# A change to a kernel

A Trainium2 kernel in raw Bass for eight cores. Each change is traced through the code before it is run; then its result is given, and at the end why.

## The inputs

The reference program's inputs, by name, type and shape, before any split over the cores:

~~~text
x: float32 [32, 64, 256]
ctx_512: float32 [32, 64, 64]
L0_attn_q_w: float32 [256, 256]
L0_attn_q_b: float32 [256]
L0_attn_k_w: float32 [256, 256]
L0_attn_k_b: float32 [256]
L0_attn_v_w: float32 [256, 256]
L0_attn_v_b: float32 [256]
L0_attn_o_w: float32 [256, 256]
L0_attn_o_b: float32 [256]
L0_xattn_q_norm_w: float32 [256]
L0_xattn_k_norm_w: float32 [64]
L0_xattn_w_out: float32 [256, 256]
L0_ffn_Wq: float32 [256, 256]
L0_ffn_Wk: float32 [256, 256]
L0_ffn_Wv: float32 [256, 256]
L0_ffn_Wo: float32 [256, 256]
L0_ffn_w_ln1: float32 [256]
L0_ffn_w_ln2: float32 [256]
L0_ffn_Wr: float32 [8, 256]
L0_ffn_Wg: float32 [8, 512, 256]
L0_ffn_Wu: float32 [8, 512, 256]
L0_ffn_Wd: float32 [8, 256, 512]
L1_attn_w_qkv: float32 [384, 256]
L1_attn_b_qkv: float32 [384]
L1_attn_w_out: float32 [256, 256]
L1_attn_b_out: float32 [256]
L1_xattn_Wq: float32 [2048, 256]
L1_xattn_w_kc_q: float32 [16, 128, 192]
L1_xattn_w_kc_kv: float32 [16, 128, 64]
L1_xattn_W_qr: float32 [16, 192, 64]
L1_xattn_W_kr: float32 [16, 64, 64]
L1_xattn_Wo: float32 [256, 2048]
L1_ffn_weight_up: float32 [1024, 256]
L1_ffn_weight_down: float32 [256, 1024]
L1_ffn_norm_weight: float32 [256]
L1_ffn_gamma: float32 [256]
~~~

## The kernel

This version passes the check below. Parts that the changes do not touch are left out, as marked.

~~~python
from collections import namedtuple
from contextlib import ExitStack
import math
import numpy as np
import concourse.bass as bass
from concourse import mybir
ALU = mybir.AluOpType
ACT = mybir.ActivationFunctionType
AX = mybir.AxisListType
F32 = mybir.dt.float32
BF16 = mybir.dt.bfloat16
F32R = mybir.dt.float32r
U32 = mybir.dt.uint32
CORES = 8
B, S, D = 32 // CORES, 64, 256
DC = 64
P = 128
PAIRS = B // 2
TOK = B * S
KC = D // P
E, I = 8, 512
GT = min(512, TOK)
H1, QC, KV = 16, 192, 64
QH = QC // 2
# ... lines 25 to 51 left out
def shape_tables():
# ... lines 53 to 57 left out
    sin, cos = rope_tables(S, 16, False)
    sign = np.where(np.arange(16) < 8, -1.0, 1.0)
    out["cos16"], out["sin16"] = np.tile(cos, (2, 1)), np.tile(sin * sign, (2, 1))
    out["mask_g4"] = (r[:, None] % 64) // 16 == np.arange(4)
# ... lines 62 to 68 stand in the diff
    out["cos64"], out["sin64"] = np.tile(cos, (2, 1)), np.tile(sin * sign, (2, 1))
    fold = [(0, 0), (1, 0), (1, 1), (2, 1)]
    out["mask_fold"] = np.stack([(t * P + r) // QH == 2 * p + h for t, p in fold for h in range(2)], 1)
# ... lines 72 to 79 left out
    def __init__(self, sem, base=0):
        self.sem, self.base = sem, base
def pipelined(eng, groups, per, stages):
    deepest = max(lag for _, lag in stages)
    for unit in range(groups * per + deepest):
        for stage, lag in stages:
            if 0 <= unit - lag < groups * per:
                stage((unit - lag) // per, (unit - lag) % per)
def wait_done(eng, sem, unit, times=1):
    eng.wait_ge(sem.sem, sem.base + (unit + 1) * times)
def wait_freed(eng, sem, unit, back, times=1):
    if isinstance(unit, int) and unit < back:
        return
    eng.wait_ge(sem.sem, sem.base + (unit + 1 - back) * times)
def least(value, limit):
    return min(value, limit) if isinstance(value, int) else value
def decoder(nc, dram, out):
    with ExitStack() as ctx:
        def sbuf(name, shape, dt=F32):
            return ctx.enter_context(nc.sbuf_tensor(name, shape, dt))
        def signals_of(prefix, names):
            return {n: Signal(ctx.enter_context(nc.semaphore(f"{prefix}_{n}"))) for n in names.split()}
# ... lines 102 to 107 left out
        with nc.sbuf_tensor("XT_r", [P, KC, TOK], F32R) as XT_r:
# ... lines 109 to 111 left out
        with nc.sbuf_tensor("big_r", [P, 16384], F32R) as big_r, nc.sbuf_tensor("mid_r", [P, 12288], F32R) as mid_r:
            with nc.sbuf_tensor("work_r", [P, 9792], F32R) as work_r:
# ... lines 114 to 126 left out
        ps = ctx.enter_context(nc.psum_tensor("ps", [P, 8, 512], F32))
        T, SM = part(tables, TABLES), part(small, SMALL)
# ... lines 129 to 131 left out
        x_parts = big_r[:, 11008:11008 + 2 * KC * TOK].rearrange("p (n k t) -> p n k t", n=2, k=KC)
# ... lines 133 to 139 left out
        kbd = wk.kbd.rearrange("p (b n) -> p b n", b=2)
        vbd = wk.vbd.rearrange("p (b n) -> p b n", b=2)
# ... lines 142 to 146 left out
        xe = wk.xe.rearrange("p (b k t) -> p b k t", b=2, k=KC)
# ... lines 148 to 152 left out
        def stat_cols(slot, j, n=1):
            return stat[:, slot * 64 + j:slot * 64 + j + n]
        def dve_add_residual(L, i, slot, unit, pair, acc, out_ready, acc_times=1):
# ... lines 156 to 182 left out
        def dve_norm_rms(L, unit, slot, to):
            wait_done(nc.vector, L.s.rstd, unit)
            nc.vector.tensor_scalar(to, xn[:, slot].rearrange("p (a c) -> p a c", a=2), stat_cols(slot, 8), stat_cols(slot, 25),
                                    ALU.subtract, ALU.mult).then_inc(L.s.xo.sem, 1)
        def pool_store_x(L, unit, slot, pair):
            wait_done(nc.gpsimd, L.s.y, unit)
            nc.gpsimd.tensor_tensor(X[:, pair, :], X[:, pair, :], xn[:, slot], ALU.add).then_inc(L.s.x_stored.sem, 1)
# ... lines 190 to 193 left out
        def dve_mean_square(L, unit, slot):
            wait_done(nc.vector, L.s.ss, unit)
            nc.vector.tensor_scalar(stat_cols(slot, 13), stat_cols(slot, 12), 1.0 / D, L.rms, ALU.mult,
                                    ALU.add).then_inc(L.s.ms.sem, 1)
        def pool_rms(L, unit, slot):
            wait_done(nc.gpsimd, L.s.ms, unit)
            nc.gpsimd.tensor_tensor(stat_cols(slot, 14), stat_cols(slot, 13), T.negsq, ALU.pow).then_inc(L.s.rr.sem, 1)
# ... lines 201 to 208 stand in the diff
                wait_freed(nc.tensor, L.s.xe, unit, 1)
# ... lines 210 to 243 stand in the diff
        def wait_sublayer(eng, L):
            eng.wait_ge(L.s.x_stored.sem, L.s.x_stored.base + PAIRS)
            if L.transposes:
                wait_done(eng, L.s.xt_stored if L.router else L.s.xe, PAIRS - 1)
# ... lines 248 to 278 left out
        def lin_pe():
# ... lines 280 to 283 left out
            def project(i, k):
# ... lines 285 to 363 left out
        def lin_dve():
# ... lines 365 to 386 left out
            def keep_heads(i, k):
# ... lines 388 to 391 left out
                for b in range(2):
                    ins = dve.tensor_tensor(kvz[:, k, 2 * b:2 * b + 2, :], ps[:, 4 + b, 0:272].rearrange("p (h n) -> p h n", h=2),
                                            mask, ALU.mult)
                ins.then_inc(s.kvz_masked.sem, 1)
            def divide(i, k):
# ... lines 397 to 406 left out
                for h in range(2):
                    rec = lin_rec[:, k, 8 * h:8 * h + 8, None].broadcast_to([P, 8, 16])
                    ins = dve.tensor_tensor(an[:, k, h * P:(h + 1) * P].rearrange("p (n e) -> p n e", n=8),
# ... lines 410 to 426 left out
        def soft(kind, drop, **k):
# ... lines 428 to 435 left out
            if kind == "self0":
                signals["y"] = Signal(soft_sems["own_y"].sem)
# ... lines 438 to 444 stand in the diff
        QUANT = "xw amax gam inv_gam q1 q2 part down own_y"
        def only(names):
            return " ".join(n for n in counted if n not in names.split())
        cross = soft("cross", QUANT + " xn ss ms rr summed k xt_stored x_high qk_psum v_psum xb avT1 routed lg", scale=0.25, rms=1e-5, next_eps=1e-5, xt_scale=SM.ln1, masked=True, v_ahead=None)
# ... lines 449 to 451 left out
        latent = soft("latent", "xn avt x_high rope xq kbd qk_psum v_psum xb ss ms rr xo routed lg xtr xe xt_stored " + QUANT, scale=1.0,
                      next_eps=1e-6, v_ahead=None, transposes=False)
        ffn = soft("ffn", only("xw amax gam inv_gam q1 q2 xo xtr xe scored exped pt0 pt1 ptc0 ptc1 part down o y stats aggr "
                               "eps rstd xn x_stored"), transposes=False)
        qry = named(**signals_of("qry", "q mult add t out"), high=Signal(lin.s.ex.sem, PAIRS), low=Signal(lin.s.qk.sem, PAIRS))
# ... lines 457 to 461 left out
        x_high = sbuf("x_high", [P, KC, TOK], F32R)
        latent_k = sbuf("latent_k", [P, PAIRS, P])
        qts = sbuf("qts", [P, H1 // 2, TOK])
# ... lines 465 to 468 left out
        def score_banks(L, u):
            second = {"cross": ps[:, 5:8:2, :], "self0": ps[:, 6:8, :], "latent": ps[:, 5:8:2, :]}
            return second[L.kind] if u and L.kind in second else ps[:, 0:2, :]
# ... lines 472 to 497 left out
        key_turn = sems("key_turn", "copied cross_psum cross_copied")
# ... lines 499 to 511 left out
        def spread_cross_keys_pool():
            nc.gpsimd.wait_ge(key_turn.cross_copied.sem, 1)
            for p in range(PAIRS):
                dst = kbd[:, p, 0:512].rearrange("p (b g t) -> p b g t", b=2, g=4)
                keys = kT[:, p, 0].rearrange("p (b t) -> p b t", b=2)[:, :, None, :].broadcast_to([P, 2, 4, 64])
                nc.gpsimd.tensor_tensor(dst, keys, T.mask_g4[:, None, :, None].broadcast_to([P, 2, 4, 64]), ALU.mult).then_inc(cross.s.kbd.sem, 1)
        def cross_values_act():
# ... lines 519 to 521 left out
            for p in range(PAIRS):
                for b in range(2):
                    for x in range(2):
                        dst = head_values(cross, p)[64 * x:64 * x + 64, b, :, 16 * x:16 * x + 16]
                        src = ctx_tok[64 * b:64 * b + 64, p, :].rearrange("p (g x d) -> p g x d", g=2, x=2)[:, :, x, :]
                        ins = act.activation(dst, src, ACT.Copy)
# ... lines 528 to 538 left out
        def latent_keys_act():
            nc.scalar.wait_ge(latent.s.qk_t.sem, latent.s.qk_t.base + 1)
            nc.scalar.activation(latent_k[:, :, :], ps[:, 7, 256:512].rearrange("p (b t) -> p b t", b=2), ACT.Copy).then_inc(key_turn.copied.sem, 1)
        def latent_values_act():
            act, s = nc.scalar, latent.s
            act.wait_ge(s.zero.sem, s.zero.base + 1)
            act.wait_ge(fold.kv.sem, 4)
            for p in range(PAIRS):
                for b in range(2):
                    for x in range(2):
                        ins = act.activation(vbd[64 * x:64 * x + 64, p, b * P + 64 * x:b * P + 64 * x + 64],
                                             ctx_tok[64 * b:64 * b + 64, p, :], ACT.Copy)
                ins.then_inc(s.vbd.sem, 1)
        def keep_warm(bank, n):
            for _ in range(n):
                nc.tensor.matmul(ps[:, bank, :], ident_bf[:, :], causal[:, :], start=True, stop=True)
        def soft_pe(L):
            s, pe = L.s, nc.tensor
            def project(i, k):
                u, us, p, slot, a = at(L, i, k)
# ... lines 559 to 564 stand in the diff
                        mm = pe.transpose(ps[:, 6, m * P:(m + 1) * P], xq[:, slot, m * P:(m + 1) * P], T.ident)
# ... lines 566 to 571 stand in the diff
                wq, wkk, nk = (early.f_q, early.f_k, 2) if L.kind == "self0" else (l1a_w.a_q, l1a_w.a_k, 1)
                for w, n, bank, at0 in ((wq, 2, q_bank(L, p), 0), (wkk, nk, k_bank(L, p), 256)):
                    for m in range(n):
                        for kc in range(KC):
# ... lines 576 to 578 left out
            def project_values(i, k):
# ... lines 580 to 585 left out
                wait_freed(pe, s.vbd, p, 1)
                wait_freed(pe, s.xe, p, L.v_ahead + 1)
                if L.router:
                    wait_freed(pe, s.lg, p, L.v_ahead + 2)
                if L.kind == "self1":
                    pe.wait_ge(key_turn.copied.sem, 1)
                for kc in range(KC):
                    mm = pe.matmul(ps[:, 7 if L.kind == "self1" else 5, 256:256 + nv], XT[:, kc, p * P:(p + 1) * P], wv[:, kc * nv:(kc + 1) * nv],
                                   start=kc == 0, stop=kc == 1)
                mm.then_inc(s.v_psum.sem, 1)
# ... lines 596 to 608 stand in the diff
                    for c in range(2):
                        pe.matmul(score_banks(L, u)[:, c, :], ident_bf[:, :], causal[:, :], start=True, stop=True)
                for b in range(2):
                    rb = slice(64 * b, 64 * b + 64)
                    for c in range(2):
                        rc = slice(64 * c, 64 * c + 64)
# ... lines 615 to 624 stand in the diff
                                mm = pe.matmul(score_banks(L, u)[rb, c, a * 256:(a + 1) * 256], qT[rc, slot, a, rb],
                                               kbd[rc, slot, n * 256:(n + 1) * 256], start=False, stop=True,
                                               skip_group_check=True)
                mm.then_inc(s.scored.sem, 1)
            def turn(i, k):
# ... lines 630 to 636 left out
                for half, copied, full in ((0, s.ptc0, s.pt0), (1, s.ptc1, s.pt1)):
                    wait_freed(pe, copied, u, 1)
# ... lines 639 to 659 left out
            def values(i, k):
# ... lines 661 to 667 left out
                for n in range(8):
# ... lines 669 to 672 left out
                    for b in range(2):
                        rb = slice(64 * b, 64 * b + 64)
# ... lines 675 to 677 left out
            def turn_heads(i, k):
                u, us, p, slot, a_unit = at(L, i, k)
                if L.kind != "self1":
                    wait_done(pe, s.subbed, PAIRS - 1)
# ... lines 682 to 689 left out
            def project_out(i, k):
# ... lines 691 to 693 left out
                if L.kind == "latent":
                    if p:
                        wait_freed(pe, s.y, p, 1)
# ... lines 697 to 702 stand in the diff
                    wait_done(pe, s.subbed, PAIRS - 1)
                pairs = {"cross": [(avT[:, us, a], early.x_o, a) for a in range(2)],
# ... lines 705 to 708 left out
                    rhs = o_parts[:, at0[0], at0[1]] if w is None else w[:, at0 * D:(at0 + 1) * D]
                    mm = pe.matmul(ps[:, 7, 0:D], lhs, rhs, start=n == 0, stop=n == len(pairs) - 1)
# ... lines 711 to 718 stand in the diff
            if L.kind == "latent":
                run(pe, L, [(turn, g.turn), (scores, g.scores), (project_out, g.out), (latent_values, g.turn)])
                return
            stages = [(scores, g.scores)] + ([(project, g.project)] if L.kind == "self1" else []) + ([(project_values, g.values_in)] if L.kind != "cross" else [])
            stages += [(turn, g.turn)] + (fold_stage(fold_pe, 0) if L.kind == "self1" else []) + [(turn_heads, g.out)]
            stages += [(values, g.turn), (project_out, g.out)]
            stages += [(turn_x, g.turn_x)] + (fold_stage(fold_pe, 1) if L.kind == "self1" else [(project, g.project)])
            run(pe, L, stages)
        def soft_act(L):
# ... lines 728 to 735 stand in the diff
                    return
                wait_done(act, s.qk_t if L.kind == "cross" else s.qk_psum, p)
                wait_freed(act, s.scored, p, 2, L.upp)
                if L.kind in ("cross", "self0"):
                    act.activation(qT[:, slot], ps[:, q_bank(L, p), 0:256].rearrange("p (a t) -> p a t", a=2),
                                   ACT.Copy).then_inc(s.q.sem, 1)
                else:
                    for m in range(2):
                        ins = act.activation(qT[:, slot, m], ps[:, 6, m * P:(m + 1) * P], ACT.Identity, bias=SM.l1_qb[:, m:m + 1])
                    ins.then_inc(s.q.sem, 1)
                    wait_freed(act, s.kbd, p, 2)
                    act.activation(kT[:, slot, 0], ps[:, 6, 256:384], ACT.Identity, bias=SM.l1_kb).then_inc(s.k.sem, 1)
            def spread_v(i, k):
# ... lines 749 to 755 left out
                for b in range(2):
                    rb = slice(64 * b, 64 * b + 64)
                    for x in range(2):
                        rx = slice(64 * x, 64 * x + 64)
                        dst = head_values(L, slot)[rx, b, :, 16 * x:16 * x + 16].rearrange("p (c a g) d -> p c a g d", c=2, a=2)
                        src = ps[rb, 5, 256:512].rearrange("p (a c g x d) -> p a c g x d", a=2, c=2, g=2, x=2)
                        for c in range(2):
                            ins = act.activation(dst[:, c], src[:, :, c, :, x, :], ACT.Copy)
# ... lines 764 to 779 left out
            def copy_av(i, k):
                u, us, p, slot, a = at(L, i, k)
                if L.kind == "latent":
                    wait_freed(act, s.o, p, 1)
                    act.wait_ge(s.av.sem, s.av.base + 2 * u + 1)
                    act.activation(c_parts[:, 0, 0:4], ps[:, 4, :].rearrange("p (n t) -> p n t", n=4), ACT.Copy).then_inc(s.avT.sem, 1)
                    wait_done(act, s.av, u, 2)
                    act.activation(c_parts[:, 0, 4:8], ps[:, 6, :].rearrange("p (n t) -> p n t", n=4), ACT.Copy).then_inc(s.avT1.sem, 1)
# ... lines 788 to 794 left out
                act.activation(avT[:, us, 0:wide // P], ps[:, bank, 0:wide].rearrange("p (a t) -> p a t", t=P), ACT.Copy).then_inc(s.avT.sem, 1)
# ... lines 796 to 800 left out
            stages += [(copy_pt, g.turn)] + (fold_stage(fold_act, 0) if L.kind == "self1" else [])
            stages += [(copy_av, g.out)] if L.kind != "latent" else []
            stages += [(square, g.out + 1)] if not L.norm else []
# ... lines 804 to 821 stand in the diff
        def soft_dve(L):
            s, dve = L.s, nc.vector
            def bank(u):
                return score_banks(L, u).rearrange("p c (n t) -> p c n t", t=64)
            def top(i, k):
                u, us, p, slot, a = at(L, i, k)
                wait_done(dve, s.scored, u)
                dve.tensor_reduce(scores_max[:, us].rearrange("p (c n) -> p c n", c=2), bank(u), AX.X, ALU.max).then_inc(s.maxed.sem, 1)
            def below_top(i, k):
# ... lines 831 to 833 left out
                dve.tensor_tensor(sd[:, us].rearrange("p (c n t) -> p c n t", c=2, t=64), bank(u),
                                  scores_max[:, us].rearrange("p (c n) -> p c n", c=2)[:, :, :, None].broadcast_to([P, 2, 8, 64]), ALU.subtract).then_inc(s.subbed.sem, 1)
            def inverse_sum(i, k):
                u, us, p, slot, a = at(L, i, k)
                wait_done(dve, s.exped, u)
                dve.tensor_reduce(scores_sum[:, us], sd[:, us].rearrange("p (n t) -> p n t", t=64), AX.X,
                                  ALU.add).then_inc(s.summed.sem, 1)
# ... lines 841 to 846 left out
            def divide_heads(i, k):
# ... lines 848 to 855 left out
                dst = head_out[:, us, 0:16 * d].rearrange("p (m x d) -> p m x d", x=2, d=d)
                dve.tensor_tensor(dst, out_heads[:, :, 0:2 * d].rearrange("p m (x d) -> p m x d", x=2),
                                  inv[:, :, :, None].broadcast_to([P, 8, 2, d]), ALU.mult).then_inc(s.normed.sem, 1)
            def rotate_q(i, k):
# ... lines 860 to 872 left out
                for m in range(2):
                    ins = dve.tensor_tensor(xq[:, slot, m * P:(m + 1) * P].rearrange("p (c g d) -> p c g d", c=2, g=4),
                                            by_tile(xr)[:, m], by_tile(part2)[:, m], ALU.add)
                ins.then_inc(s.xq.sem, 1)
            def spread_k(i, k):
# ... lines 878 to 880 left out
                for m in range(2):
                    dst = kbd[:, slot, m * 512:(m + 1) * 512].rearrange("p (b g t) -> p b g t", b=2, g=4)
# ... lines 883 to 888 stand in the diff
                wait_freed(dve, s.av, u, 1, 2 if L.kind == "latent" else 1)
                dve.tensor_copy(pT[:, 4:8], ps[:, 3, :].rearrange("p (n t) -> p n t", n=4)).then_inc(s.ptc1.sem, 1)
            def spread_v(i, k):
# ... lines 892 to 897 left out
                for b in range(2):
                    rb = slice(64 * b, 64 * b + 64)
                    for x in range(2):
                        rx = slice(64 * x, 64 * x + 64)
                        dst = head_values(L, slot)[rx, b, :, 8 * x:8 * x + 8]
                        src = ps[rb, 7, 256:320].rearrange("p (g x d) -> p g x d", g=4, x=2)[:, :, x, :]
                        bias = SM.l1_vb[rb].rearrange("p (g x d) -> p g x d", g=4, x=2)[:, :, x, :]
                        ins = dve.tensor_tensor(dst, src, bias, ALU.add)
                ins.then_inc(s.vbd.sem, 1)
            def post(step):
                def stage(i, k):
                    u, us, p, slot, a = at(L, i, k)
                    if a == L.upp - 1:
                        step(p, slot)
                return stage
            def add(p, slot):
# ... lines 914 to 949 left out
        def soft_pool(L):
            s, pool = L.s, nc.gpsimd
            if L.kind in ("self0", "self1"):
# ... lines 953 to 958 stand in the diff
                split_low(pool, moe.w_low_pool, 1, 2)
            def load(i, k):
# ... lines 961 to 963 left out
                if L.bias_x:
                    pool.tensor_tensor(X[:, p, :], X[:, p, :], SM.l1_ob, ALU.add).then_inc(s.xb.sem, 1)
            def spread_k(i, k):
# ... lines 967 to 970 left out
                wait_freed(pool, s.scored, p, 2, L.upp)
                heads, mask = (8, T.mask_g8) if L.kind == "self1" else (4, T.mask_g4)
                for m in range(2 if L.kind == "self0" else 1):
                    n = 2 * heads * 64
                    dst = kbd[:, slot, m * n:(m + 1) * n].rearrange("p (b g t) -> p b g t", b=2, g=heads)
                    keys = kT[:, slot, m].rearrange("p (b t) -> p b t", b=2)[:, :, None, :].broadcast_to([P, 2, heads, 64])
                    ins = pool.tensor_tensor(dst, keys, mask[:, None, :, None].broadcast_to([P, 2, heads, 64]), ALU.mult)
                ins.then_inc(s.kbd.sem, 1)
            def post(step):
                def stage(i, k):
                    u, us, p, slot, a = at(L, i, k)
                    if a == L.upp - 1:
                        step(p, slot)
                return stage
            g = L.lags
            stages = [(load, g.scores)] if L.bias_x else []
            if not L.norm:
                stages += [(post(lambda p, slot: pool_rms(L, p, slot)), g.out + 1)]
# ... lines 989 to 995 stand in the diff
            run(pool, L, stages)
        def cross_keys_dve():
# ... lines 998 to 1003 left out
            def step(ins):
                n[0] += 1
                ins.then_inc(s.dve_keys.sem, 1)
# ... lines 1007 to 1010 left out
            dve.tensor_scalar(ss, ss, 1.0 / DC, 1e-5, ALU.mult, ALU.add).then_inc(s.key_ms.sem, 1)
# ... lines 1012 to 1032 left out
        moe = sems("moe", "top idx gap ex one p1 p2 idxf hot hot1 hot2 cw cwe gu silu h h_high h_low w_high w_low w_low_pool down acc")
# ... lines 1034 to 1201 left out
        def split_high_act(e, n):
            nc.scalar.wait_ge((ld.expert0, ld.expert1)[e % 2].sem, 16 * (e // 2) + 16)
            nc.scalar.activation(piece_of(w_parts[e % 2][:, 0], n), piece_of(raw[e % 2], n), ACT.Copy).then_inc(moe.w_high.sem, 1)
        def split_low(eng, done, e, n):
            eng.wait_ge(moe.w_high.sem, PIECES * e + n + 1)
            eng.tensor_tensor(piece_of(w_parts[e % 2][:, 1], n), piece_of(raw[e % 2], n),
                              piece_of(w_parts[e % 2][:, 0], n).bitcast(F32), ALU.subtract).then_inc(done.sem, 1)
# ... lines 1209 to 1224 left out
        norm = named(stats=Signal(moe.top.sem, PAIRS), aggr=Signal(moe.idx.sem, PAIRS), eps=Signal(moe.gap.sem, 1),
                     rstd=Signal(moe.ex.sem, 1), x=Signal(lin.s.an.sem, PAIRS), xtr=Signal(lin.s.atr.sem, PAIRS),
                     xe=Signal(lin.s.anT.sem, PAIRS))
# ... lines 1228 to 1230 left out
        def norm_dve():
# ... lines 1232 to 1238 left out
            dve.tensor_scalar(norm_rstd, norm_moments[:, :, 1], LN_EPS, None, ALU.add).then_inc(norm.eps.sem, 1)
            dve.wait_ge(norm.rstd.sem, norm.rstd.base + 1)
            for p in range(PAIRS):
                dve.tensor_scalar(X[:, p, :], X[:, p, :], norm_moments[:, p, 0:1], norm_rstd[:, p:p + 1], ALU.subtract,
                                  ALU.mult).then_inc(norm.x.sem, 1)
        def norm_pool():
# ... lines 1245 to 1250 stand in the diff
                    for kc in range(KC):
                        at0 = kc * 2 * P + q * P
                        mm = nc.tensor.transpose(ps[:, n, at0:at0 + P], X[:, 2 * n + q, kc * P:(kc + 1) * P], T.ident)
                mm.then_inc(norm.xtr.sem, 1)
        def norm_act():
            for n in range(PAIRS // 2):
                nc.scalar.wait_ge(norm.xtr.sem, norm.xtr.base + n + 1)
                nc.scalar.activation(XT[:, :, 2 * n * P:2 * (n + 1) * P], ps[:, n, :].rearrange("p (k t) -> p k t", k=KC),
                                     ACT.Copy).then_inc(norm.xe.sem, 1)
        fold = named(**signals_of("fold", "psum act dve kv"), low=Signal(lin.s.low.sem, PAIRS),
                     x_high=Signal(lin.s.kb.sem, PAIRS), x_low=Signal(lin.s.vb.sem, PAIRS))
# ... lines 1262 to 1270 left out
        def fold_stage(do, place):
# ... lines 1272 to 1275 left out
            for lag in range(0, len(FOLD_TURNS), 2 * PAIRS):
                def stage(i, k, lag=lag):
                    turn = lag + 2 * PAIRS * i + k
# ... lines 1279 to 1327 left out
        def fold_dve(n):
# ... lines 1329 to 1335 left out
            else:
                parts, full = fold_places(n)
                dve.wait_ge(fold.act.sem, n + 1)
                dve.tensor_tensor(parts[1], full, parts[0].bitcast(F32), ALU.subtract).then_inc(fold.dve.sem, 1)
        def fold_low_pool(n):
            kind, at0 = steps[n]
            if kind == "s":
                nc.gpsimd.wait_ge(fold.act.sem, n + 1)
                nc.gpsimd.tensor_tensor(fold_s[1][:, at0 // 2, at0 % 2], fold_s_full[:, at0 // 2, at0 % 2],
                                        fold_s[0][:, at0 // 2, at0 % 2].bitcast(F32), ALU.subtract).then_inc(fold.low.sem, 1)
        def rotate_kv_dve():
            dve = nc.vector
            t1 = mid[:, 2048:2048 + PAIRS * KV].rearrange("p (t n) -> p t n", t=PAIRS)
            t2 = mid[:, 3072:3072 + PAIRS * KV].rearrange("p (t n) -> p t n", t=PAIRS)
            dve.tensor_tensor(t1, ctx_tok[:, :, :], T.cos64[:, None, :].broadcast_to([P, PAIRS, KV]), ALU.mult).then_inc(fold.kv.sem, 1)
            for x in range(2):
                dst, src = slice(32 * x, 32 * x + 32), slice(32 - 32 * x, 64 - 32 * x)
                dve.tensor_tensor(t2[:, :, dst], ctx_tok[:, :, src], T.sin64[:, None, dst].broadcast_to([P, PAIRS, 32]),
                                  ALU.mult).then_inc(fold.kv.sem, 1)
            dve.wait_ge(fold.kv.sem, 3)
            dve.tensor_tensor(ctx_tok[:, :, :], t1, t2, ALU.add).then_inc(fold.kv.sem, 1)
# ... lines 1357 to 1367 stand in the diff
                for t in range(3):
                    j = 3 * u + t
                    wait_freed(pe, qry.mult, j, 3)
                    for x in range(2):
                        for y, (a, b) in enumerate(PRODUCTS):
                            for kc in range(KC):
                                at0 = x * H1 * QH + (3 * k + t) * P
                                mm = pe.matmul(ps[:, 2 * t + x, 0:GT], fold_q[:, a, kc, at0:at0 + P],
                                               (x_high, XT_r)[b][:, kc, bass.ds(i * GT, GT)], start=y + kc == 0, stop=y + kc == 3)
# ... lines 1377 to 1386 stand in the diff
                        for y, (a, b) in enumerate(PRODUCTS):
                            mm = pe.matmul(ps[:, 6 + pair, 0:GT], fold_s[a][:, k, x, m], rotated[k % 2][:, b, t, x], start=n + y == 0,
                                           stop=n + y == 5)
                    mm.then_inc(qry.t.sem, 1)
            pipelined(pe, TOK // GT, 4, [(make, 0), (to_keys, 1)])
        def wait_rotated_freed(eng, u, t):
            if u >= 2:
                eng.wait_ge(qry.t.sem, 2 * (u - 1) - (1 if t == 0 else 0))
        def query_dve():
            dve = nc.vector
            def low(j):
                u, t = j // 3, j % 3
                wait_rotated_freed(dve, u, t)
                wait_done(dve, qry.high, j)
                dve.tensor_tensor(rotated[u % 2][:, 1, t], turned[:, t, 0::2], rotated[u % 2][:, 0, t].bitcast(F32), ALU.subtract).then_inc(qry.low.sem, 1)
            steps_of_query = 4 * (TOK // GT) * 3
            for j in range(steps_of_query + 2):
                if j < steps_of_query:
                    k, t = j // 3 % 4, j % 3
                    wait_done(dve, qry.q, j)
                    wait_freed(dve, qry.low, j, 3)
                    halves_in = ps[:, 2 * t:2 * t + 2, 0:GT].rearrange("p x (b s) -> p x b s", s=S)
                    for n in range(2):
                        table = rope_q[:, 2 * n:2 * n + 2, t, None, :].broadcast_to([P, 2, GT // S, S])
                        ins = dve.tensor_tensor(turned[:, t, 2 * n:2 * n + 2].rearrange("p x (b s) -> p x b s", s=S), halves_in, table, ALU.mult)
                    ins.then_inc(qry.mult.sem, 1)
                if j >= 2:
                    low(j - 2)
        def query_pool():
            pool = nc.gpsimd
            def combine(i, k):
                u = 4 * i + k
                for t in range(3):
# ... lines 1420 to 1443 stand in the diff
        up_q = sbuf("up_q", [P, KC * HID], BF16)[:, :]
        down_q = sbuf("down_q", [P, HID // P * D], F32R)[:, :]
# ... lines 1446 to 1448 left out
        def ternary_sum_act(n):
            nc.scalar.wait_ge(ld.ffn.sem, 16)
            nc.scalar.activation((up_q, down_q)[n], (fw.up, fw.down)[n], ACT.Abs, accum_out=tst[:, n:n + 1]).then_inc(tern.sums.sem, 1)
# ... lines 1452 to 1622 left out
            sp.dma_start(big[:, 12288:], dram["latent"][:, 12288:]).then_inc(ld.latent_q.sem, 16)
            wait_parts(sp, E - 2)
            sp.dma_start(big[:, 4096:7168], dram["latent"][:, 4096:7168]).then_inc(ld.latent_kq.sem, 16)
            sp.wait_ge(moe.down.sem, PAIRS * E)
            sp.dma_start(big[:, 7168:12288], dram["latent"][:, 7168:12288]).then_inc(ld.latent_o.sem, 16)
            sp.dma_start(big[:, 0:4096], dram["latent"][:, 0:4096]).then_inc(ld.latent_s.sem, 16)
# ... lines 1629 to 1634 left out
        def _(pool):
# ... lines 1636 to 1648 left out
            pool.wait_ge(norm.xe.sem, norm.xe.base + PAIRS // 2)
            soft_pool(grouped)
            wait_sublayer(pool, grouped)
            pool.memset(wk.vbd, 0.0).then_inc(latent.s.zero.sem, 1)
# ... lines 1653 to 1656 left out
        def _(pe):
            lin_pe()
            pe.wait_ge(ld.early.sem, 16)
            pe.wait_ge(setup.causal.sem, 1)
            pe.wait_ge(setup.ident.sem, 1)
# ... lines 1662 to 1677 stand in the diff
        def _(act):
            lin_act()
            soft_act(cross)
# ... lines 1681 to 1690 left out
        @block.vector
        def _(dve):
# ... lines 1693 to 1702 stand in the diff
            moe_dve()
            dve.wait_ge(moe.acc.sem, PAIRS * E)
            norm_dve()
            dve.wait_ge(norm.xe.sem, norm.xe.base + PAIRS // 2)
# ... lines 1707 to 1743 left out
    latent = {"wq": i["L1_xattn_Wq"].reshape(H1, P, D).transpose(1, 0, 2), "wkcq": i["L1_xattn_w_kc_q"].transpose(1, 0, 2),
              "wqr": top64(wqr), "wkr": top64(i["L1_xattn_W_kr"].transpose(2, 0, 1).reshape(KV, -1)),
              "wkckv": i["L1_xattn_w_kc_kv"].transpose(1, 0, 2), "wo": halves(i["L1_xattn_Wo"].T)}
# ... lines 1747 to 1754 left out
    own = slice(core * B, (core + 1) * B)
# ... lines 1756 to 1770 left out
~~~

## The check

Each version is built for the chip and then run in the instruction-level simulator with its race detector on. The run must end, and the outputs must be finite and agree with the reference within bounds. A version can fail by a data race, a semaphore race, a deadlock, NaN or inf, wrong values, a read of memory that it has not written, or a refusal by the build. The simulator fills memory that was never written with NaN and refuses most reads of bytes that still belong to an earlier tile.

## Change 1, to the kernel above

~~~diff
--- before.py
+++ after.py
@@ -62,7 +62,7 @@
     out["mask_g8"] = (r[:, None] % 64) // 8 == np.arange(8)
     sin, cos = rope_tables(S, QC, True)
     rows = (np.arange(3)[None, :] * P + r[:, None]) % QH
-    kinds = [cos[:, :QH], sin[:, :QH], sin[:, QH:], cos[:, QH:]]
+    kinds = [cos[:, :QH], -sin[:, :QH], sin[:, QH:], cos[:, QH:]]
     out["rope_q"] = np.stack([k.T[rows] for k in kinds], 1).reshape(P, -1)
     sin, cos = rope_tables(S, KV, True)
     sign = np.where(np.arange(KV) < KV // 2, -1.0, 1.0)
@@ -201,8 +201,8 @@
         def dve_scale_rms(L, unit, slot):
             wait_done(nc.vector, L.s.rr, unit)
             nc.vector.tensor_scalar(xo[:, slot], xn[:, slot], stat_cols(slot, 14), None, ALU.mult).then_inc(L.s.xo.sem, 1)
-        def xt_bank(L, p):
-            return {"cross": 2, "self0": (5, 3)[p], "self1": 6}[L.kind]
+        def xt_bank(L, p, kc):
+            return (4, (3, 5)[kc])[p] if L.kind == "self0" else 2 if L.kind == "cross" else p
         def pe_transpose_x(L, unit, slot):
             wait_done(nc.tensor, L.s.xo if L.rms else L.s.x_stored, unit)
             if not L.router:
@@ -210,34 +210,37 @@
             if L.v_ahead is not None:
                 nc.tensor.wait_ge(L.s.vbd.sem, L.s.vbd.base + least(unit + 1 + L.v_ahead, PAIRS))
             if L.kind == "self1":
-                wait_freed(nc.tensor, fold.x_low, unit, 1)
+                wait_done(nc.tensor, L.s.subbed, 2 * PAIRS - 1)
             src = xo[:, slot] if L.rms else X[:, unit, :]
             for kc in range(KC):
-                mm = nc.tensor.transpose(ps[:, xt_bank(L, unit), kc * P:(kc + 1) * P], src[:, kc * P:(kc + 1) * P], T.ident)
+                mm = nc.tensor.transpose(ps[:, xt_bank(L, unit, kc), kc * P:(kc + 1) * P], src[:, kc * P:(kc + 1) * P], T.ident)
             mm.then_inc(L.s.xtr.sem, 1)
         def act_copy_xt(L, unit, slot):
             wait_done(nc.scalar, L.s.xtr, unit)
             for kc in range(KC):
                 scale = L.xt_scale[:, kc:kc + 1] if L.xt_scale is not None else 1.0
                 dst = x_parts[:, 0, kc, unit * P:(unit + 1) * P] if L.router else x_high[:, kc, unit * P:(unit + 1) * P] if L.kind == "self1" else XT[:, kc, bass.ds(unit * P, P)]
-                a = nc.scalar.activation(dst, ps[:, xt_bank(L, unit), kc * P:(kc + 1) * P], ACT.Copy, scale=scale)
-            a.then_inc((L.s.x_high if L.router else L.s.xe).sem, 1)
+                a = nc.scalar.activation(dst, ps[:, xt_bank(L, unit, kc), kc * P:(kc + 1) * P], ACT.Copy, scale=scale)
+                if L.router:
+                    a.then_inc(L.s.x_high.sem, 1)
+            if not L.router:
+                a.then_inc(L.s.xe.sem, 1)
         def act_copy_router_xt(L, unit):
             wait_done(nc.scalar, L.s.xt_stored, unit)
             for kc in range(KC):
-                a = nc.scalar.activation(xe[:, unit, kc, :], ps[:, xt_bank(L, unit), kc * P:(kc + 1) * P], ACT.Copy,
+                a = nc.scalar.activation(xe[:, unit, kc, :], ps[:, xt_bank(L, unit, kc), kc * P:(kc + 1) * P], ACT.Copy,
                                          scale=L.xt_scale[:, kc:kc + 1])
             a.then_inc(L.s.xe.sem, 1)
         def dve_low_x(L, unit, slot):
             wait_done(nc.vector, L.s.xe, unit)
             own = slice(unit * P, (unit + 1) * P)
-            nc.vector.tensor_tensor(XT_r[:, :, own], ps[:, 6, 0:KC * P].rearrange("p (k t) -> p k t", k=KC),
+            nc.vector.tensor_tensor(XT_r[:, :, own], ps[:, unit, 0:KC * P].rearrange("p (k t) -> p k t", k=KC),
                                     x_high[:, :, own].bitcast(F32), ALU.subtract).then_inc(fold.x_low.sem, 1)
         def dve_store_low_xt(L, unit):
-            wait_done(nc.vector, L.s.x_high, unit)
             for kc in range(KC):
+                nc.vector.wait_ge(L.s.x_high.sem, L.s.x_high.base + KC * unit + kc + 1)
                 own = slice(unit * P, (unit + 1) * P)
-                ins = nc.vector.scalar_tensor_tensor(out=x_parts[:, 1, kc, own], in0=ps[:, xt_bank(L, unit), kc * P:(kc + 1) * P],
+                ins = nc.vector.scalar_tensor_tensor(out=x_parts[:, 1, kc, own], in0=ps[:, xt_bank(L, unit, kc), kc * P:(kc + 1) * P],
                                                      scalar=L.xt_scale[:, kc:kc + 1], in1=x_parts[:, 0, kc, own].bitcast(F32),
                                                      op0=ALU.mult, op1=ALU.subtract)
             ins.then_inc(L.s.xt_stored.sem, 1)
@@ -438,7 +441,7 @@
             project = 1 if kind == "cross" else 0
             n = project + (1 if kind == "latent" else 2)
             turn = n + (2 if kind == "latent" else 1)
-            turn_x = turn + 3
+            turn_x = turn + (2 if kind == "self1" else 3)
             lags = named(project=project, scores=n, values_in=n, turn=turn, out=turn + 1, turn_x=turn_x, route=turn_x + 1)
             return named(**{**dict(lags=lags, kind=kind, upp=1, bias_x=False, norm=True, rms=None, transposes=True, router=False,
                                    xt_scale=None, v_ahead=3, masked=False, twice=False, next_eps=None, s=named(**signals)), **k})
@@ -559,6 +562,7 @@
                 if a:
                     return
                 if L.kind == "cross":
+                    keep_warm(5, 2 if p else 18)
                     wait_done(pe, s.xq, p)
                     wait_freed(pe, s.q, p, 1)
                     for m in range(2):
@@ -566,6 +570,9 @@
                     mm.then_inc(s.qk_t.sem, 1)
                     return
                 if L.kind == "self0":
+                    if p == PAIRS - 1:
+                        keep_warm(2, 2)
+                        pe_transpose_x(cross, p, slot)
                     wait_done(pe, cross.s.xe, p)
                 else:
                     wait_freed(pe, s.k, p, 1)
@@ -596,13 +603,18 @@
             def scores(i, k):
                 u, us, p, slot, a_unit = at(L, i, k)
                 if L.kind == "latent":
-                    pe.wait_ge(qry.out.sem, 8)
-                    pe.wait_ge(key_turn.copied.sem, 1)
-                else:
-                    wait_done(pe, s.q, p)
-                    wait_done(pe, s.kbd, p)
-                    if L.kind == "self1":
-                        wait_freed(pe, s.subbed, u, 1)
+                    if p == 0:
+                        for copied, heads in ((6, (4, 5)), (7, (6,)), (8, (7,))):
+                            pe.wait_ge(qry.out.sem, copied)
+                            mm = latent_scores_pe(p, heads)
+                    else:
+                        mm = latent_scores_pe(p, range(8))
+                    mm.then_inc(s.scored.sem, 1)
+                    return
+                wait_done(pe, s.q, p)
+                wait_done(pe, s.kbd, p)
+                if L.kind == "self1":
+                    wait_freed(pe, s.subbed, u, 1)
                 if not L.masked:
                     pe.matmul(score_banks(L, u)[:, 0, 0:2], ident_bf[:, :], ident_bf[:, 0:2], start=True, stop=True)
                 if L.masked:
@@ -615,10 +627,6 @@
                         if L.kind == "self1":
                             mm = pe.matmul(ps[rb, c, :], qT[rc, slot, a_unit, rb], kbd[rc, slot, b * 512:(b + 1) * 512],
                                            start=True, stop=True)
-                        elif L.kind == "latent":
-                            for h in range(8):
-                                mm = pe.matmul(score_banks(L, p)[rb, c, h * 64:(h + 1) * 64], qts[rc, h, p * P + 64 * b:p * P + 64 * b + 64],
-                                               latent_k[rc, p, rb], start=True, stop=True)
                         else:
                             for a in range(2):
                                 n = b if L.kind == "cross" else 2 * a + b
@@ -697,6 +705,8 @@
                         keep_warm(7, 6)
                     wait_done(pe, c_low, u, 2)
                 else:
+                    if L.kind == "self1" and p == PAIRS - 1:
+                        keep_warm(3, 6)
                     wait_done(pe, s.avT, u)
                 wait_freed(pe, s.y, p, 1)
                 if L.kind != "self1":
@@ -711,8 +721,14 @@
                 mm.then_inc(s.o.sem, 1)
             def turn_x(i, k):
                 u, us, p, slot, a = at(L, i, k)
+                if L.kind == "cross":
+                    if p == PAIRS - 1:
+                        return
+                    keep_warm(3, 3)
                 if L.kind == "self0":
                     keep_warm(2, 3)
+                if L.kind == "self1" and p == PAIRS - 1:
+                    keep_warm(3, 11)
                 if a == L.upp - 1:
                     pe_transpose_x(L, p, slot)
             g = L.lags
@@ -728,8 +744,21 @@
             s, act = L.s, nc.scalar
             def copy_xt(i, k):
                 u, us, p, slot, a = at(L, i, k)
+                if L.kind == "cross" and p == PAIRS - 1:
+                    return
                 if a == L.upp - 1:
                     act_copy_xt(L, p, slot)
+            def split_ahead(i, k):
+                if k == 0:
+                    split_high_act(0, 2)
+                    split_high_act(1, 0)
+                else:
+                    act.wait_ge(fold.kv.sem, 4)
+                    split_high_act(1, 1)
+                    split_high_act(1, 2)
+            def copy_last_xt(i, k):
+                if k == 0:
+                    act_copy_xt(cross, PAIRS - 1, PAIRS - 1)
             def copy_qkv(i, k):
                 u, us, p, slot, a = at(L, i, k)
                 if a:
@@ -804,18 +833,15 @@
             stages += [(copy_xt, g.turn_x)] if L.transposes else []
             stages += [(copy_router_xt, g.turn_x + 2)] if L.router else []
             if L.kind == "self0":
-                stages += [(lambda i, k: k or split_high_act(1, 2), g.out)]
+                stages += [(lambda i, k: k or ternary_sum_act(1), g.out)]
             if L.kind == "cross":
                 stages += [(lambda i, k: k or ternary_sum_act(0), g.scores), (lambda i, k: k or split_high_act(0, 0), g.scores),
                            (lambda i, k: k and split_high_act(0, 1), g.out)]
             stages += [(exponent, g.scores)]
-            if L.kind == "self0":
-                stages += [(lambda i, k: k or ternary_sum_act(1), g.project)]
-            if L.kind == "self0":
-                stages += [(lambda i, k: k and split_high_act(1, 1), g.scores)]
             stages += [(copy_av, g.turn)] if L.kind == "latent" else [(copy_qkv, g.project)] if L.kind != "self1" else []
             if L.kind == "self0":
-                stages += [(lambda i, k: k and split_high_act(0, 2), g.project), (lambda i, k: k and split_high_act(1, 0), g.project)]
+                stages += [(copy_last_xt, g.project)]
+                stages += [(split_ahead, g.project)]
             if L.kind == "self1":
                 stages = [(copy_qkv, g.project)] + stages
             run(act, L, stages + (fold_stage(fold_act, 1) if L.kind == "self1" else []))
@@ -883,6 +909,10 @@
                     keys = ps[:, k_bank(L, p), 256 + m * P:256 + (m + 1) * P].rearrange("p (b t) -> p b t", b=2)[:, :, None, :]
                     ins = dve.tensor_tensor(dst, keys.broadcast_to([P, 2, 4, 64]), mask, ALU.mult)
                 ins.then_inc(s.kbd.sem, 1)
+                if p == 0:
+                    dve.wait_ge(cross.s.vbd.sem, PAIRS)
+                    rotate_kv_dve()
+                    split_low(dve, moe.w_low, 0, 0)
             def copy_pt(i, k):
                 u, us, p, slot, a = at(L, i, k)
                 wait_done(dve, s.pt1, u)
@@ -953,6 +983,7 @@
                 clear_values_pool(L)
             if L.kind == "self0":
                 pool.wait_ge(fold.kv.sem, 4)
+                split_low(pool, moe.w_low, 0, 1)
                 split_low(pool, moe.w_low_pool, 0, 2)
                 split_low(pool, moe.w_low_pool, 1, 0)
                 split_low(pool, moe.w_low, 1, 1)
@@ -989,7 +1020,7 @@
             if L.norm:
                 stages += [(post(lambda p, slot: pool_rstd(L, p, slot)), g.out)]
             if L.kind == "self0":
-                stages += [(post(lambda p, slot: pool_store_x(L, p, slot, p)), g.out)]
+                stages += [(post(lambda p, slot: pool_store_x(L, p, slot, p)), g.out + 2)]
             stages += [(spread_k, g.project)] if L.kind == "self1" else []
             if L.kind == "self1":
                 stages += fold_stage(fold_low_pool, 0) + fold_stage(fold_low_pool, 1)
@@ -1245,6 +1276,7 @@
             nc.gpsimd.wait_ge(norm.eps.sem, norm.eps.base + 1)
             nc.gpsimd.tensor_tensor(norm_rstd, norm_rstd, T.negsq.broadcast_to([P, PAIRS]), ALU.pow).then_inc(norm.rstd.sem, 1)
         def norm_pe():
+            keep_warm(1, 12)
             for n in range(PAIRS // 2):
                 for q in range(2):
                     nc.tensor.wait_ge(norm.x.sem, norm.x.base + 2 * n + q + 1)
@@ -1357,11 +1389,22 @@
         turned = work[:, 0:12 * GT].rearrange("p (b n t) -> p b n t", b=3, n=4)
         rotated = [t.rearrange("p (a n x t) -> p a n x t", a=2, n=3, x=2) for t in (big_r[:, 0:12 * GT], work_r[:, 4672:4672 + 12 * GT])]
         rope_q = T.rope_q.rearrange("p (n t s) -> p n t s", n=4, t=3)
+        def latent_scores_pe(p, heads):
+            banks = score_banks(latent, p)
+            for b in range(2):
+                rb = slice(64 * b, 64 * b + 64)
+                for c in range(2):
+                    rc = slice(64 * c, 64 * c + 64)
+                    for h in heads:
+                        mm = nc.tensor.matmul(banks[rb, c, h * 64:(h + 1) * 64], qts[rc, h, p * P + 64 * b:p * P + 64 * b + 64],
+                                              latent_k[rc, p, rb], start=True, stop=True)
+            return mm
         def query_pe():
             pe = nc.tensor
             def make(i, k):
                 u = 4 * i + k
                 if k == 0:
+                    keep_warm(5, 4)
                     pe.wait_ge(fold.act.sem, H1)
                     pe.wait_ge(fold.dve.sem, H1)
                     pe.wait_ge(fold.x_low.sem, fold.x_low.base + PAIRS)
@@ -1377,10 +1420,16 @@
                     mm.then_inc(qry.q.sem, 1)
             def to_keys(i, k):
                 u = 4 * i + k
-                wait_freed(pe, qry.out, u, 1, 2)
+                if k == 3:
+                    pe.wait_ge(qry.out.sem, 4)
+                    pe.wait_ge(qry.mult.sem, 3 * u + 1)
+                    pe.wait_ge(key_turn.copied.sem, 1)
+                    latent_scores_pe(0, range(4))
                 pe.wait_ge(fold.act.sem, H1 + 8 + 2 * k + 2)
                 pe.wait_ge(fold.low.sem, fold.low.base + 2 * k + 2)
                 for pair in range(2):
+                    if u:
+                        pe.wait_ge(qry.out.sem, 2 * (u - 1) + pair + 1)
                     pe.wait_ge(qry.low.sem, qry.low.base + 3 * u + 2 + pair)
                     terms = [(x, m, t) for m, (t, q) in enumerate(TILE_PAIRS) if q == pair for x in range(2)]
                     for n, (x, m, t) in enumerate(terms):
@@ -1420,24 +1469,27 @@
                     j = 3 * u + t
                     b = t
                     wait_done(pool, qry.mult, j)
-                    pool.tensor_tensor(turned[:, b, 0], turned[:, b, 0], turned[:, b, 1], ALU.subtract)
-                    pool.tensor_tensor(turned[:, b, 2], turned[:, b, 2], turned[:, b, 3], ALU.add).then_inc(qry.add.sem, 1)
+                    pool.tensor_tensor(turned[:, b, 0::2], turned[:, b, 0::2], turned[:, b, 1::2], ALU.add).then_inc(qry.add.sem, 1)
             pipelined(pool, TOK // GT, 4, [(combine, 0)])
         def query_act():
             act = nc.scalar
-            def high(i, k):
-                u = 4 * i + k
-                for t in range(3):
-                    b = t
-                    wait_rotated_freed(act, u, t)
-                    wait_done(act, qry.add, 3 * u + t)
-                    act.activation(rotated[u % 2][:, 0, t], turned[:, b, 0::2], ACT.Copy).then_inc(qry.high.sem, 1)
-            def copy(i, k):
-                u = 4 * i + k
-                for pair in range(2):
-                    wait_done(act, qry.t, 2 * u + pair)
-                    act.activation(qts[:, 2 * k + pair], ps[:, 6 + pair, 0:GT], ACT.Copy).then_inc(qry.out.sem, 1)
-            pipelined(act, TOK // GT, 4, [(high, 0), (copy, 1)])
+            def high(u, t):
+                wait_rotated_freed(act, u, t)
+                wait_done(act, qry.add, 3 * u + t)
+                act.activation(rotated[u % 2][:, 0, t], turned[:, t, 0::2], ACT.Copy).then_inc(qry.high.sem, 1)
+            def copy(u, pair):
+                wait_done(act, qry.t, 2 * u + pair)
+                act.activation(qts[:, 2 * u + pair], ps[:, 6 + pair, 0:GT], ACT.Copy).then_inc(qry.out.sem, 1)
+            for u in range(4):
+                high(u, 0)
+                high(u, 1)
+                if u:
+                    copy(u - 1, 0)
+                high(u, 2)
+                if u:
+                    copy(u - 1, 1)
+            for pair in range(2):
+                copy(3, pair)
         tern = sems("tern", "sums total mean inv scaled up down gs")
         ffn_raw = big[:, 12288:16384]
         fw = part(ffn_raw, FFN)
@@ -1662,16 +1714,17 @@
             soft_pe(cross)
             soft_pe(causal_self)
             ternary_total_pe()
+            keep_warm(1, 4)
             wait_done(pe, causal_self.s.xt_stored, PAIRS - 1)
             moe_pe()
             pe.wait_ge(moe.acc.sem, PAIRS * E)
             norm_pe()
             latent_keys_pe()
+            keep_warm(1, 2)
             pe.wait_ge(norm.xe.sem, norm.xe.base + PAIRS // 2)
             pe.wait_ge(ld.l1a.sem, 80)
             soft_pe(grouped)
             query_pe()
-            pe.wait_ge(qry.out.sem, TOK // GT * 8)
             soft_pe(latent)
             ffn_pe()
         @block.scalar
@@ -1693,10 +1746,6 @@
             cross_keys_dve()
             lin_dve()
             soft_dve(cross)
-            dve.wait_ge(cross.s.vbd.sem, PAIRS)
-            rotate_kv_dve()
-            for n in range(2):
-                split_low(dve, moe.w_low, 0, n)
             soft_dve(causal_self)
             ternary_mean_dve()
             wait_sublayer(dve, causal_self)
~~~

### Trace

1. The diff, hunk by hunk.
- `rope_q` gains `-sin`; `query_pool` uses one ADD over both halves.
- `xt_bank` takes `kc`: self0 uses 4, then (3,5); cross uses 2; self1 uses bank p.
- `x_high` is incremented per kc, and DVE waits per kc.
- self1 `turn_x` lag falls to turn+2, and its transposes wait on `subbed`.
- `keep_warm` calls are added on banks 1, 2, 3 and 5.
- The last cross transpose and copy move into self0.
- Latent scores move to `latent_scores_pe`, heads 0-3 of pair 0 inside `to_keys`.
- ACT splits are regrouped in `split_ahead`.
- DVE's `rotate_kv_dve` and split (0,0) move into `spread_k`; split (0,1) moves to Pool.
- Pool `x_stored` moves to out+2.
- `query_act` is unrolled; `qry.out` waits are per pair.

2. Rope sign. The old code formed turned0 - turned1 and turned2 + turned3. With table 1 negated, `turned[:, b, 0::2] + turned[:, b, 1::2]` gives the same values. The tile is F32 in SBUF, so Pool may use it. Only one add signal per j remains. This closes.

3. Last cross pair. PAIRS = 32/8/2 = 2. Cross `turn_x` returns at p=1. In self0 `project(1)`, PE runs `keep_warm(2,2)`, then `pe_transpose_x(cross, 1, slot)`, then waits `cross.s.xe` at 2. ACT at unit 0 runs `copy_qkv(0)` and then `copy_last_xt`, which waits `xtr` at 2. Does ACT block PE? `copy_qkv(0)` needs `qk_psum` 1 from PE `project(0)`, which needs only `xe` 1 from the cross phase. No cycle follows from these lines. Bank 2 was read by ACT for pair 0 before `xe` 1, which PE has already waited for. This closes; the lines between the ACT phases are left out.

4. Cross warm-ups. `keep_warm(5, 18)` runs before the `xq` wait. Cross scores first use bank 5 at u=1, unit 4; the projects are at units 1 and 2. Whether the linear phase still has a reader of bank 5 rests on omitted lines. `keep_warm(3,3)` runs at unit 7, after `turn_heads(1)` at unit 6, whose inputs depend on the consumed turn results. No printed line faults it.

5. Query and latent. `to_keys` at k=3 waits `qry.out` 4 (heads 0-3), `qry.mult` 3·3+1 = 10 and `key_turn.copied`, then writes banks 0 and 1. Are these free? `turned` t=0 of unit 3 is read from banks 0 and 1, and mult 10 is exactly j=9, so they are. `scores` then waits out 6, 7 and 8 for heads 4,5, then 6, then 7. Each pair's PSUM reuse waits 2(u-1)+pair+1. ACT `copy(u-1,0)` precedes `high(u,2)`, and `to_keys(u-1)` needs no `low` later than unit u-1 and no `qry.out` that ACT issues after `copy(u-1,0)`, so there is no cycle. This closes.

6. self1 transposes. They use banks 0 and 1 after `subbed` reaches 2·PAIRS = 4, so DVE has read all scores. `dve_low_x` waits `xe` and reads bank p. The two pairs have separate banks. This closes.

7. `x_high` per kc. The new DVE waits are 1, 2, 3, 4. For p=1 the copies sit in banks 3 and 5. For p=0, `xt_bank` gives 4 for both kc. After ACT signals 1 it reads bank 4 columns 128:256, while DVE may read columns 0:128. The Trainium skill's PSUM page states that ScalarE and VectorE reads of one bank and quadrant collide. The old wait for both copies is gone, and no printed wait separates these reads for p=0. This remains open as a possible bank conflict.

8. `moe.w_low`. Before, DVE ran (0,0) and (0,1) ahead of `soft_dve(causal_self)`, and Pool's (1,1) also incremented `w_low`. Could (1,1) come early in the old code? ACT's `split_high_act(1,1)` stood after `exponent` at k=1, which lies behind DVE's self0 score work, itself after both DVE splits. Pool's (1,1) waits `w_high` at 3+1+1 = 5 (three pieces per expert), so its increment always came third.

9. The same in the new code. DVE in `spread_k`, p=0, does `rotate_kv_dve()` and then `split_low(dve, moe.w_low, 0, 0)`. Pool does `pool.wait_ge(fold.kv.sem, 4)`, then (0,1) on `w_low`, (0,2) and (1,0) on `w_low_pool`, and (1,1) on `w_low`. ACT `split_ahead` issues (0,2) and (1,0) at k=0, then waits `fold.kv` 4 and issues (1,1) and (1,2) at k=1. `fold.kv` 4 fires before DVE's (0,0) has completed. Is there another link from (0,0) to Pool's (1,1)? ACT `copy_qkv(1)` waits `qk_psum` 2; PE `project(1)` waits `cross.s.xe` 2. The DVE `kbd` signal of p=0 also comes before (0,0). The printed lines give no link.

10. So `w_low` can reach 2 as {(0,0), (0,1)} or as Pool's {(0,1), (1,1)}. A wait at 2 for expert 0 no longer identifies the pieces. PE reaches `moe_pe` only after self0 `xt_stored`, which follows (0,0) on DVE, so PE is covered. SP has `wait_parts(sp, E - 2)`, and refilling `raw[0]` needs such a wait earlier, with no DVE link. Its body and earlier calls are left out. If it waits for `w_low` 2, a load could overwrite `raw[0]` while DVE still reads piece (0,0).

11. Remaining places. Pool `x_stored` at out+2 has the same lag as `turn_x` at turn+3 = out+2, but self0's transposes wait for `xo` and not for it; `wait_sublayer` waits for `x_stored`. The norm and MoE warm-ups use bank 1; their neighbouring readers are partly hidden. Operands are legal: `ternary_sum_act` only moved, and Pool touches SBUF only.

12. Weighing. Two orderings were loosened: the p=0 bank 4 reads and the `w_low` increments. The increment mix arises earlier, in the self0 projection, and an early wait at 2 by an engine that does not know (0,0) complete is ambiguous on every build. The bank overlap comes later. The forecast is a semaphore race on `moe.w_low`, with the bank 4 conflict second. Uncertainty remains because the waiter is hidden.

Verdict before the run: it fails with a semaphore race (chance of passing: 40 in 100).

### Result

The version failed with a semaphore race.

~~~text
SemaphoreRace: SP (I-69) waits for semaphore $239 moe_w_low >= 2, which can be met by DVE (I-3003) (incremented it to 1), Pool (I-143) (incremented it to 2) and also by Pool (I-143) (incremented it to 2), Pool (I-149) (incremented it to 3): on hardware the wait may pass after either.
~~~

## Trying a fix

Steps 9 and 10 found it: DVE I-3003 is piece (0,0), Pool I-143 is (0,1) and I-149 is (1,1); SP I-69 waits for 2. Pool must wait for `moe.w_low` at 2 before (1,1), keeping the moved work where it is.

~~~diff
--- before.py
+++ after.py
@@ -987,4 +987,5 @@
                 split_low(pool, moe.w_low_pool, 0, 2)
                 split_low(pool, moe.w_low_pool, 1, 0)
+                pool.wait_ge(moe.w_low.sem, 2)
                 split_low(pool, moe.w_low, 1, 1)
                 split_low(pool, moe.w_low_pool, 1, 2)
~~~

Only (0,0) and (0,1) can now make the count 2, because (1,1) follows both. The added wait should close no cycle: Pool already waits for `fold.kv` 4 from the same DVE stage, and (0,0) follows there needing only `w_high` 1 from the cross phase. No count changes. Left-out waits and data races behind the first message remain, as does the bank 4 read overlap of step 7; they are the main doubt. Chance of passing: 83 in 100.

The patched version failed with a data race.

~~~text
PsumBankConflict: PSUM bank conflict (core 0): DVE READ(ps) and the earlier Activation READ(ps) both use PSUM bank 4, partitions 0-31, and nothing orders them: the earlier instruction is Activation instruction #66 and engine DVE is only synchronized with Activation instructions through #65. Two engines may not access one 2048-byte PSUM bank within the same 32-partition quadrant at the same time, reads included and whether or not their bytes overlap (here partitions 0-127 on Activation and 0-127 on DVE): the bank is one single-ported RAM per partition and the hardware does not arbitrate. On trn2 the NEFF runs to completion and NRT reports TRAINIUM_NC_ERROR_TYPE_PSUM_COLLISION (NRT_EXEC_COMPLETED_WITH_ERR, code 1004), a colliding read can return corrupted data and a colliding Activation or DVE write is mostly dropped; measured for every pairing of a PE write, an Activation read or write and a DVE read or write in one block, clean across quadrants and across banks. Order the two with a semaphore wait, or put them on different banks. (neuron-cc's scheduler fences such pairs, in a pass co
~~~

### A second try, on top of the first

The first try closed its fault: the `moe_w_low` race is gone, and another that it hid now shows, the overlap of step 7. DVE reads `ps` bank 4 while Activation instruction #66 may still read it; DVE is ordered only through #65. For unit 0 of self0, `xt_bank` gives 4 for both kc. The change signals `x_high` after each copy, so #65 is likely the copy of kc 0 and #66 that of kc 1. `dve_store_low_xt` waits for 0 + 0 + 1 = 1 and reads columns 0:128 as ACT reads 128:256. Unit 0 has to wait for both increments, count 2. Unit 1 has banks 3 and 5, so its waits for 3 and 4 may stay. Another bank for unit 0 would rest on left-out readers; the wait does not.

~~~diff
--- before.py
+++ after.py
@@ -239,5 +239,5 @@
         def dve_store_low_xt(L, unit):
             for kc in range(KC):
-                nc.vector.wait_ge(L.s.x_high.sem, L.s.x_high.base + KC * unit + kc + 1)
+                nc.vector.wait_ge(L.s.x_high.sem, L.s.x_high.base + KC * unit + (kc + 1 if unit else KC))
                 own = slice(unit * P, (unit + 1) * P)
                 ins = nc.vector.scalar_tensor_tensor(out=x_parts[:, 1, kc, own], in0=ps[:, xt_bank(L, unit, kc), kc * P:(kc + 1) * P],
~~~

Both ACT reads of bank 4 now come before the first DVE read, and `act_copy_router_xt` already waits for `xt_stored`, so ACT returns only after DVE. ACT issues its two copies without needing DVE between them, so no cycle arises, and the increments stay as they were. Unit 1 keeps its split waits on separate banks. The remaining doubt is a further conflict at the warm-up banks or in left-out lines. Chance of passing: 82 in 100.

The patched version passed the check.

The pass confirms both waits together. The first wait alone failed, the second alone was not run, and the patched version was not run on a chip. They cure both faults. They give up two overlaps: Pool's split (1,1), and all that follows it on Pool, now waits for DVE's (0,0), and for unit 0 of self0 DVE no longer starts on kc 0 while ACT copies kc 1. That second overlap was part of the change; unit 1 keeps it.

## Why change 1 failed

A wait for a count names its producers only if no other increment can stand in for one of them. By the settled rule, the increment of (1,1) is safe when it is ordered after SP's wait, or after both increments which that wait counts. `pool.wait_ge(moe.w_low.sem, 2)` gives the second. `fold.kv` could not, since it is complete before DVE's split has run. Before the change, the piece order on ACT that step 8 recounts gave it.

The second fault has its own rule, from the message and the Trainium skill's PSUM page: ACT and DVE may not read one bank in one quadrant at the same time, whichever columns they read. The old `x_high` increment came after both copies and so kept the engines apart.

The rule that a wait met by different increments fails comes from the check and the message. On a chip SP could pass while DVE still reads piece (0,0); if its next DMA refills `raw[0]`, that split reads wrong bytes. Likely, since the body of `wait_parts` is left out; not run.

The trace in hindsight. The forecast was right. Steps 9 and 10 decided it: step 10 named the second combination, {(0,1), (1,1)}, exactly as the message does. It rested on the left-out body of `wait_parts`; the message settles that SP waits for 2. Step 7 left a bank 4 conflict open. The first run did not settle it, since it stopped on the semaphore; the run of the first try did, and showed it to be a fault that the check reports. Step 12 ranked the two in the order in which they appeared. The patched version waits for both copies for unit 0, while unit 1, in banks 3 and 5, keeps a wait per copy. Steps 3 and 4 also leaned on omitted lines; the patched version passed with their warm-ups unchanged.

To carry over. When increments of one counting semaphore come from more than one engine, check that each increment which a wait does not count is ordered after that wait, or after the increments that it counts; a shared earlier signal such as `fold.kv` does not give the second, if it fires before one of the counted increments. When one signal is split into one per piece, so that a second engine may access a piece in PSUM while the first still works on the next, check also that the two pieces lie in different banks or in different quadrants.
